# A change to a kernel

A Trainium2 kernel in raw Bass. Each change is traced through the code before it is run; then its result is given, and at the end why.

## The inputs

From the reference program:

~~~python
kernel_name = 'mk_seq_postln_d2_jaxref_r4_4c2688'
~~~

The reference program's inputs, by name, type and shape:

~~~text
L0_attn_x: float32 [2, 1024, 512]
L0_attn_Wk: float32 [512, 512]
L0_attn_Wv: float32 [512, 512]
L0_attn_Wr: float32 [512, 512]
L0_attn_Wo: float32 [512, 512]
L0_attn_time_decay: float32 [16, 32]
L0_attn_time_first: float32 [16, 32]
L0_ffn_SU_ug: float32 [512]
L0_ffn_SU_dp: float32 [2048]
L0_ffn_Wscale_ug: float32 [4096]
L0_ffn_Wscale_dp: float32 [512]
L0_ffn_W_up: float32 [2048, 512]
L0_ffn_W_gate: float32 [2048, 512]
L0_ffn_W_down: float32 [512, 2048]
L1_attn_qkv_w: float32 [1536, 512]
L1_attn_qkv_b: float32 [1536]
L1_attn_out_w: float32 [512, 512]
L1_attn_out_b: float32 [512]
L1_ffn_router_w: float32 [8, 512]
L1_ffn_shared_gate: float32 [352, 512]
L1_ffn_shared_up: float32 [352, 512]
L1_ffn_shared_down: float32 [512, 352]
L1_ffn_w_gate: float32 [8, 352, 512]
L1_ffn_w_up: float32 [8, 352, 512]
L1_ffn_w_down: float32 [8, 512, 352]
~~~

## The kernel

This version passes the check below. Parts that the changes do not touch are left out, as marked.

~~~python
# ... lines 1 to 3 stand in the diff
from concourse import mybir
ALU = mybir.AluOpType
ACT = mybir.ActivationFunctionType
AX = mybir.AxisListType
F32 = mybir.dt.float32
F32R = mybir.dt.float32r
BF16 = mybir.dt.bfloat16
U32 = mybir.dt.uint32
P = 128
C = 512
KT = C // P
# ... lines 15 to 17 left out
TB = 512
NB = TOKENS // TB
TT = TB // P
# ... lines 21 to 24 left out
def at_least(eng, sem, value):
    if isinstance(value, int) and value <= 0:
        return
    eng.wait_ge(sem, value)
def alone(eng):
    eng.nop(nofuse=True)
class Bench:
    def __init__(self, nc, tag):
        self.nc, self.tag, self.ctx, self.sems = nc, tag, ExitStack(), []
# ... lines 34 to 38 left out
    def sb(self, name, shape, dt=F32):
        return self.ctx.enter_context(self.nc.sbuf_tensor(self.tag + name, shape, dt))
# ... lines 41 to 48 left out
    def sem(self, name):
        self.sems.append(self.nc.alloc_semaphore(self.tag + name))
        return self.sems[-1]
# ... lines 52 to 56 left out
        self.nc.all_engine_barrier()
def f32(ap):
    return ap.bitcast(F32)
def product3(pe, out, lhs, rhs, cut_l, cut_r, first, last, **kw):
    (lh, ll), (rh, rl) = lhs, rhs
    pe.matmul(out, cut_l(ll), cut_r(rh), start=first, stop=False, **kw)
# ... lines 63 to 76 stand in the diff
        self.added = b.sem("ln_added")
        self.stats_taken = b.sem("ln_stats_taken")
        self.mv_taken = b.sem("ln_mv_taken")
        self.veps = b.sem("ln_veps")
        self.rooted = b.sem("ln_rooted")
        self.scaled = b.sem("ln_scaled")
    def rows(self, i, t=0, count=1):
        return bass.ds((i % self.slots) * TT + t if self.slots > 1 else t, count)
    def tile(self, i, t):
        return self.res[:, self.rows(i, t), :].rearrange("p o c -> p (o c)")
    def load(self, eng, i):
        at_least(eng, self.stored, (i - self.slots + 1) * DMA)
        if self.slots > 1 and not (isinstance(i, int) and i == 0):
            eng.wait_ge(self.added, (i - 1) * TT + 1)
        alone(eng)
        eng.dma_start(self.res[:, self.rows(i, 0, TT), :], self.src[:, bass.ds(i * TT, TT), :]).then_inc(self.loaded, DMA)
    def last(self, i):
        return isinstance(i, int) and i == NB - 1
    def store(self, eng, i):
        if self.last(i):
            for t in range(TT):
                eng.wait_ge(self.scaled, i * TT + t + 1)
                eng.dma_start(self.dst[:, i * TT + t, :], self.tile(i, t)).then_inc(self.stored, DMA)
            return
        eng.wait_ge(self.scaled, (i + 1) * TT)
        alone(eng)
        eng.dma_start(self.dst[:, bass.ds(i * TT, TT), :], self.res[:, self.rows(i, 0, TT), :]).then_inc(self.stored, DMA)
    def finish(self, eng):
        eng.wait_ge(self.stored, (NB - 1 + TT) * DMA)
    def prepare(self, pool):
        pool.memset(self.half[:, :], -0.5).then_inc(self.half_set, 1)
    def add(self, dve, i, t, term):
        tile = self.tile(i, t)
        if t == 0:
            dve.wait_ge(self.loaded, (i + 1) * DMA)
        dve.tensor_tensor(tile, term, tile, ALU.add).then_inc(self.added, 1)
        dve.wait_ge(self.added, i * TT + t + 1)
        at_least(dve, self.rooted, i)
        alone(dve)
        dve.bn_stats(self.stats[:, t, :], tile).then_inc(self.stats_taken, 1)
# ... lines 117 to 123 stand in the diff
            pool.wait_ge(self.half_set, 1)
        if not self.last(i):
            self.root_tiles(pool, i, 0, TT, i)
            return
        for t in range(TT):
            self.root_tiles(pool, i, t, t + 1, i + t)
    def root_tiles(self, pool, i, lo, hi, before):
        pool.wait_ge(self.mv_taken, i * TT + hi)
        if lo == 0:
            at_least(pool, self.scaled, i * TT)
        alone(pool)
        rstd = self.rstd[:, lo:hi]
# ... lines 136 to 141 stand in the diff
        elif t == TT - 1:
            self.scale_tile(dve, i, t, t + 1)
    def scale_tile(self, dve, i, t, roots):
        tile = self.tile(i, t)
        if self.last(i):
            dve.wait_ge(self.rooted, i + roots)
        elif t == 0:
            dve.wait_ge(self.rooted, i + 1)
        dve.tensor_scalar(tile, tile, self.mv[:, t, 0:1], self.rstd[:, t:t + 1],
# ... lines 151 to 156 stand in the diff
        w = [b.pair(n, [P, KT, C]) for n in ("wk", "wv", "wr", "wo")]
        x_hi, x_lo = b.pair("x", [P, 2, KT, TB])
        rw_hi, rw_lo = b.pair("rw", [P, 2, KT, TB])
        keep = b.sb("keep", [P, NB])
        decay_in = b.sb("decay_in", [P, KT])
# ... lines 162 to 169 stand in the diff
        outp = [b.psum(f"out{s}", [P, C]) for s in range(2)]
        w_loaded = [b.sem(f"w_loaded{s}") for s in range(2)]
        x_loaded, small_loaded = b.sem("x_loaded"), b.sem("small_loaded")
        w_hi_ready, w_lo_ready = b.sem("w_hi_ready"), b.sem("w_lo_ready")
        x_hi_ready, x_lo_ready = b.sem("x_hi_ready"), b.sem("x_lo_ready")
# ... lines 175 to 185 stand in the diff
        @block.sync
        def _(sp):
            def load_x(i):
                at_least(sp, x_hi_ready, i)
                at_least(sp, x_lo_ready, i)
                sp.dma_start(raw_x[:, :, :], x_dram[:, :, bass.ds(i * TB, TB)]).then_inc(x_loaded, DMA)
# ... lines 192 to 218 left out
        def _(pool):
            ln.prepare(pool)
            pool.memset(first[:, :, :], 1.0).then_inc(ones_set, 1)
            def gate(i, m):
                s, j = i * KT + m, m % 2
                pool.wait_ge(rec_ready, s + 1)
                pool.wait_ge(num_ready, s + 1)
                at_least(pool, rw_hi_ready, s - 1)
                pool.tensor_tensor(rw[:, j, :], num[:, j, :], rec[:, j, :], ALU.mult).then_inc(rw_ready, 1)
                pool.wait_ge(rw_hi_ready, s + 1)
# ... lines 229 to 245 stand in the diff
        def _(act):
            def x_high(i):
                act.wait_ge(x_loaded, (i + 1) * DMA)
                at_least(act, proj_done, (i - 1) * KT * PROJ)
                act.activation(x_hi[:, i % 2, :, :], raw_x[:, :, :], ACT.Copy).then_inc(x_hi_ready, 1)
            def w_high(n):
                act.wait_ge(w_loaded[n % 2], (n // 2 + 1) * DMA)
# ... lines 253 to 281 stand in the diff
            w_high(1)
            w_high(2)
            w_high(3)
            act.wait_ge(small_loaded, 3 * DMA)
            act.activation(decay[:, :], decay_in[:, :], ACT.Exp).then_inc(decay_ready, 1)
            act.wait_ge(decay_ready, 1)
            act.activation(decay[:, :], decay[:, :], ACT.Exp, scale=-1.0).then_inc(decay_ready, 1)
# ... lines 289 to 299 stand in the diff
                s, j = i * KT + m, m % 2
                if m == 0:
                    pe.wait_ge(x_hi_ready, i + 1)
                    pe.wait_ge(x_lo_ready, i + 1)
                for n in range(PROJ):
# ... lines 305 to 311 stand in the diff
                                      k == 0, k == KT - 1)
                    mm.then_inc(proj_done, 1)
            def out(i):
                for t in range(TT):
                    if t == 0:
                        pe.wait_ge(rw_hi_ready, (i + 1) * KT)
# ... lines 318 to 328 left out
            def steps(i):
                project(i, 0)
                project(i, 1)
                out(i - 1)
                project(i, 2)
                project(i, 3)
            for i in range(1, NB - 1):
                steps(i)
            for m in range(KT):
                project(NB - 1, m)
            out(NB - 2)
# ... lines 340 to 366 stand in the diff
                at_least(dve, carry_set, s * 2)
                rate = decay[:, m:m + 1].to_broadcast([P, TB])
                dve.tensor_tensor_scan(den[:, j, :], rate, wt[:, j, :], den_carry[:, m:m + 1],
                                       ALU.mult, ALU.add).then_inc(den_ready, 1)
                dve.wait_ge(wv_ready, s + 1)
                at_least(dve, rw_ready, s - 1)
                dve.tensor_tensor_scan(num[:, j, :], rate, wv[:, j, :], num_carry[:, m:m + 1],
                                       ALU.mult, ALU.add).then_inc(num_ready, 1)
                dve.wait_ge(den_ready, s + 1)
                dve.wait_ge(er1_ready, s + 1)
                dve.tensor_scalar(den_carry[:, m:m + 1], den[:, j, TB - 1:TB], keep[:, bass.ds(i, 1)], None, ALU.mult)\
                    .then_inc(carry_set, 1)
                dve.scalar_tensor_tensor(rec[:, j, :], den[:, j, :], 1e-6, er[:, j, :], ALU.add, ALU.mult)\
                    .then_inc(dd_ready, 1)
                dve.wait_ge(num_ready, s + 1)
                dve.tensor_scalar(num_carry[:, m:m + 1], num[:, j, TB - 1:TB], keep[:, bass.ds(i, 1)], None, ALU.mult)\
                    .then_inc(carry_set, 1)
                dve.wait_ge(dd_ready, s + 1)
                dve.reciprocal(rec[:, j, :], rec[:, j, :]).then_inc(rec_ready, 1)
            def add(i):
# ... lines 387 to 428 stand in the diff
def earlier(i, per, n, slots=2):
    return i * per + (max(n - slots + 1, 0) if isinstance(n, int) else n - slots + 1)
def hadamard(n):
    h = np.ones((1, 1), np.int64)
    while h.shape[0] < n:
        h = np.block([[h, h], [h, -h]])
    return h
class Fold:
# ... lines 437 to 439 left out
    def __init__(self, b, down, down_at, z, z_at, banks, had_r):
        self.down_hi, self.down_lo = down
        z_hi, z_lo = z
        self.fly_hi, self.fly_lo = (b.overlay(n, [P, NCH, C], down_at + k * NCH * C * 4)
                                    for k, n in enumerate(("fly_hi", "fly_lo")))
        self.v_hi, self.v_lo = z_hi[:, 0:2, :], z_lo[:, 0:2, :]
        self.folded = b.overlay("folded", [P, 2, C], z_at + 2 * TB * 4)
        self.scale = b.overlay("scale", [P, C], z_at + (KT + 2) * TB * 4)
        self.banks, self.had = banks, had_r
        self.su_in, self.su = b.sb("su_dp_in", [P, NCH]), b.sb("su_dp", [P, NCH])
        self.raw_loaded, self.scale_loaded = b.sem("wd_loaded"), b.sem("scale_loaded")
        self.su_loaded, self.su_ready = b.sem("su_dp_loaded"), b.sem("su_dp_ready")
        self.fly = {"vector": b.sem("fly_vector"), "gpsimd": b.sem("fly_gpsimd")}
        self.v_hi_ready, self.v_lo_ready, self.mixed = b.sem("v_hi_ready"), b.sem("v_lo_ready"), b.sem("fold_mixed")
        self.folded_ready, self.hi_ready, self.lo_ready = b.sem("folded_ready"), b.sem("down_hi_ready"), b.sem("down_lo_ready")
# ... lines 455 to 457 left out
    def load_scale(self, sp, a):
        sp.dma_start(self.scale[:, :], a["Wscale_dp"].partition_broadcast(P)).then_inc(self.scale_loaded, DMA)
    def butterflies(self, eng, who, half):
# ... lines 461 to 464 left out
        src, dst = (t[:, :, cols].rearrange("p (g two h) n -> p g two h n", two=2, h=h)
# ... lines 466 to 474 left out
        eng.tensor_tensor(pick(dst, 0), pick(src, 0), pick(src, 1), ALU.add).then_inc(self.fly[who], 1)
        eng.tensor_tensor(pick(dst, 1), pick(src, 0), pick(src, 1), ALU.subtract).then_inc(self.fly[who], 1)
    def signs(self, act):
        act.wait_ge(self.su_loaded, DMA)
        act.activation(self.su[:, :], self.su_in[:, :], ACT.Copy, scale=float(FF) ** -0.5).then_inc(self.su_ready, 1)
    def pair(self, k):
        return [(2 * k + j, j) for j in range(2)] if 0 <= k < PAIRS else []
    def v_high(self, act, k):
        for c, j in self.pair(k):
# ... lines 484 to 487 left out
            act.activation(self.v_hi[:, j, :], self.fly_lo[:, c, :], ACT.Copy).then_inc(self.v_hi_ready, 1)
    def v_low(self, dve, k):
        for c, j in self.pair(k):
            at_least(dve, self.mixed, c - 1)
            dve.wait_ge(self.v_hi_ready, c + 1)
            dve.tensor_tensor(self.v_lo[:, j, :], self.fly_lo[:, c, :], f32(self.v_hi[:, j, :]), ALU.subtract)\
# ... lines 494 to 501 left out
    def fold(self, dve, k):
        for c, j in self.pair(k):
# ... lines 504 to 508 left out
            dve.scalar_tensor_tensor(self.folded[:, j, :], self.banks[j][:, :], self.su[:, c:c + 1], self.scale[:, :],
                                     ALU.mult, ALU.mult).then_inc(self.folded_ready, 1)
    def high(self, act, k):
        for c, j in self.pair(k):
            act.wait_ge(self.folded_ready, c + 1)
            act.activation(self.down_hi[:, c, :], self.folded[:, j, :], ACT.Copy).then_inc(self.hi_ready, 1)
    def low(self, pool, k):
        for c, j in self.pair(k):
            pool.wait_ge(self.folded_ready, c + 1)
            pool.wait_ge(self.hi_ready, c + 1)
            pool.tensor_tensor(self.down_lo[:, c, :], self.folded[:, j, :], f32(self.down_hi[:, c, :]), ALU.subtract)\
                .then_inc(self.lo_ready, 1)
def feed_forward(nc, a, src, dst, ident_in):
    with Bench(nc, "ff_") as b:
# ... lines 523 to 528 left out
        x_hi, x_lo = b.pair("x", [P, KT, TB])
# ... lines 530 to 546 left out
        z_hi_ready, z_lo_ready, x_hi_ready, x_lo_ready = (
            b.sem(n) for n in ("z_hi_ready", "z_lo_ready", "x_hi_ready", "x_lo_ready"))
# ... lines 549 to 551 left out
        ln = LayerNorm(b, src, dst)
# ... lines 553 to 555 left out
        GATE, UP = 0, 1
        def chunks(eng, i, steps, end=PAIRS):
            if isinstance(i, int) and i == 0:
                for q in range(end):
                    steps(q, q * 2)
                return
            steps(0, 0)
            with eng.Fori(1, end) as q:
                steps(q, q * 2)
# ... lines 565 to 567 left out
        def _(sp):
            def stage(i):
                at_least(sp, aux_done, i * R)
                sp.dma_start(turned_in[:, :, :], src.rearrange("(t p) c -> p t c", p=P)[:, bass.ds(i * TT, TT), :])\
                    .then_inc(staged, DMA)
            def block_steps(i, more):
                def steps(n):
                    for j in range(2):
                        at_least(sp, w_hi_ready, i * NCH + n + j - 1)
                        at_least(sp, w_lo_ready, i * NCH + n + j - 1)
                        sp.dma_start(raw[:, j], a["Wug"][n + j]).then_inc(w_loaded[j], DMA)
                steps(0)
                if isinstance(i, int) and i == 0:
                    fold.load(sp, a)
                steps(2)
# ... lines 583 to 590 left out
                with sp.Fori(2, PAIRS) as q:
                    steps(q * 2)
# ... lines 593 to 604 left out
        def _(pool):
            ln.prepare(pool)
            def w_low(s, j):
                pool.wait_ge(w_hi_ready, s + 1)
                at_least(pool, ug_done, 2 * (s - 1))
                pool.tensor_tensor(w[j][1][:, :, :, :], raw[:, j], f32(w[j][0][:, :, :, :]), ALU.subtract)\
                    .then_inc(w_lo_ready, 1)
            def block_steps(i, more):
                def steps(q, n):
                    for j in range(2):
                        k = fold_pair(i, n + j)
                        if k is not None:
                            fold.low(pool, k - 2)
                        w_low(i * NCH + n + j + 2, j)
                        if k is not None and k < 0:
                            fold.butterflies(pool, "gpsimd", n + j)
                chunks(pool, i, steps, PAIRS if more else PAIRS - 1)
# ... lines 622 to 632 left out
        def _(act):
            def z_high(i):
                act.wait_ge(flown, (i + 1) * 4)
                for k in range(KT):
                    act.activation(z_hi[:, k, :], fly[0][:, k, :], ACT.Copy).then_inc(z_hi_ready, 1)
            def x_high(i):
                act.wait_ge(z_lo_ready, (i + 1) * KT)
                for m in range(KT):
                    act.wait_ge(aux_done, i * R + KT + m + 1)
                    act.activation(x_hi[:, m, :], aux[m % 2][:, :], ACT.Copy).then_inc(x_hi_ready, 1)
            def w_high(pair, j):
                act.wait_ge(w_loaded[j], (pair + 1) * DMA)
                at_least(act, ug_done, 2 * (2 * pair + j - 1))
                act.activation(w[j][0][:, :, :, :], raw[:, j], ACT.Copy).then_inc(w_hi_ready, 1)
            def block_steps(i, more):
                def steps(q, n, ahead=True):
                    for j in range(2):
                        k = fold_pair(i, n + j)
                        if k is not None:
                            fold.high(act, k - 2)
                        act.wait_ge(ug_done, (i * NCH + n + j) * 2 + 1)
                        at_least(act, h_lo_ready, i * NCH + n + j - 1)
                        act.activation(hf[:, j, :], gate[j][:, :], ACT.Silu,
                                       scale=sc[:, GATE, bass.ds(n + j, 1)]).then_inc(g_ready, 1)
                        if ahead:
                            w_high(i * PAIRS + q + 1, j)
                        act.wait_ge(hf_ready, i * NCH + n + j + 1)
                        if isinstance(n, int) and n + j == 0:
                            at_least(act, down_done, i * TT)
                        act.activation(h_hi[:, bass.ds(n + j, 1), :], hf[:, j:j + 1, :], ACT.Copy).then_inc(h_hi_ready, 1)
                        if k is not None:
                            fold.v_high(act, k)
                if more:
                    chunks(act, i, steps)
# ... lines 667 to 669 left out
                else:
                    chunks(act, i, steps, PAIRS - 1)
                    steps(PAIRS - 1, NCH - 2, False)
# ... lines 673 to 676 left out
            act.activation(had_r[:, :], had[:, :], ACT.Copy).then_inc(had_ready, 1)
            act.activation(sc[:, :, :], sc_in[:, :, :], ACT.Copy, scale=float(C) ** -0.5).then_inc(sc_ready, 1)
# ... lines 679 to 689 left out
        def _(pe):
            def turn(i, k):
                if k == 0:
                    pe.wait_ge(staged, (i + 1) * DMA)
                if k < 2:
                    at_least(pe, x_hi_ready, i * KT)
                    at_least(pe, x_lo_ready, i * KT)
# ... lines 697 to 701 left out
            def mix(i, m):
                if m < 2:
                    pe.wait_ge(signed, (i + 1) * KT)
                else:
                    pe.wait_ge(x_hi_ready, i * KT + m - 1)
                    pe.wait_ge(x_lo_ready, i * KT + m - 1)
# ... lines 708 to 711 left out
            def down_part(i, t, first, last):
                if first == 0:
                    at_least(pe, ln.added, earlier(i, TT, t))
                for n in range(first, last):
# ... lines 716 to 725 left out
                if last == NCH:
                    mm.then_inc(down_done, 1)
            def block_steps(i, more):
                def steps(q, n):
                    for j in range(2):
                        s = i * NCH + n + j
                        pe.wait_ge(w_hi_ready, s + 1)
                        pe.wait_ge(w_lo_ready, s + 1)
                        for which, bank, read in ((GATE, gate, g_ready), (UP, up, hf_ready)):
                            at_least(pe, read, earlier(i, NCH, n + j))
                            for k in range(KT):
                                mm = product3(pe, bank[j][:, :], w[j], (x_hi, x_lo),
                                              lambda u: u[:, which, k, :], lambda u: u[:, k, :], k == 0, k == KT - 1)
                            mm.then_inc(ug_done, 1)
                        if fold_pair(i, n + j) is not None:
                            fold.mix(pe, n + j - Fold.START - 1)
                pe.wait_ge(x_hi_ready, (i + 1) * KT)
                pe.wait_ge(x_lo_ready, (i + 1) * KT)
                chunks(pe, i, steps)
                for t in range(TT):
                    if not more:
                        down_part(i, t, 0, NCH)
                    elif t < TT - 1:
# ... lines 749 to 771 left out
        def _(dve):
            def sign(i, k):
                dve.wait_ge(aux_done, i * R + k + 1)
                dve.tensor_scalar(fly[0][:, k, :], aux[k % 2][:, :], su[:, k:k + 1], None, ALU.mult).then_inc(signed, 1)
            def butterflies(i):
                assert KT == 4
                dve.wait_ge(signed, (i + 1) * KT)
                for lev in range(2):
                    src, dst = (fly[(lev + n) % 2][:, :, :].rearrange("p (g two e) n -> p g two e n", two=2, e=1 << lev)
                                for n in range(2))
                    for n, op in enumerate((ALU.add, ALU.subtract)):
                        dve.tensor_tensor(dst[:, :, n], src[:, :, 0], src[:, :, 1], op).then_inc(flown, 1)
                    dve.wait_ge(flown, i * 4 + (lev + 1) * 2)
                for k in range(KT):
                    dve.wait_ge(z_hi_ready, i * KT + k + 1)
                    dve.tensor_tensor(z_lo[:, k, :], fly[0][:, k, :], f32(z_hi[:, k, :]), ALU.subtract)\
                        .then_inc(z_lo_ready, 1)
            def x_low(i):
                for m in range(KT):
                    dve.wait_ge(x_hi_ready, i * KT + m + 1)
                    dve.tensor_tensor(x_lo[:, m, :], aux[m % 2][:, :], f32(x_hi[:, m, :]), ALU.subtract)\
                        .then_inc(x_lo_ready, 1)
            def add(i, t):
                dve.wait_ge(down_done, i * TT + t + 1)
                ln.add(dve, i, t, dn[t % 2][:, :])
            def block_steps(i, more):
                def steps(q, n):
                    for j in range(2):
                        s = i * NCH + n + j
                        k = fold_pair(i, n + j)
                        if k is not None:
                            fold.fold(dve, k - 2)
                        dve.wait_ge(g_ready, s + 1)
                        dve.wait_ge(ug_done, s * 2 + 2)
                        dve.scalar_tensor_tensor(hf[:, j, :], up[j][:, :], sc[:, UP, bass.ds(n + j, 1)], hf[:, j, :],
                                                 ALU.mult, ALU.mult).then_inc(hf_ready, 1)
                        dve.wait_ge(h_hi_ready, s + 1)
                        dve.wait_ge(hf_ready, s + 1)
                        dve.tensor_tensor(h_lo[:, bass.ds(n + j, 1), :], hf[:, j:j + 1, :],
                                          f32(h_hi[:, bass.ds(n + j, 1), :]), ALU.subtract).then_inc(h_lo_ready, 1)
                        if k is not None:
                            fold.v_low(dve, k)
                        if k is not None and k < 0:
                            fold.butterflies(dve, "vector", n + j)
                chunks(dve, i, steps)
# ... lines 817 to 819 left out
                for t in range(TT):
                    add(i, t)
# ... lines 822 to 826 left out
                    if more and t == 2:
                        x_low(i + 1)
                for t in range(TT):
                    ln.scale(dve, i, t)
# ... lines 831 to 834 left out
            x_low(0)
# ... lines 836 to 840 left out
HEADS, HD = 16, 32
HG = P // HD
UNITS = BATCHES * HEADS // HG
SCALE = HD ** -0.5
# ... lines 845 to 847 left out
PIECES = [(h, qt, lo, min(lo + TB, (qt + 1) * P))
          for h in range(HG) for qt in range(QT) for lo in range(0, (qt + 1) * P, TB)]
NP = len(PIECES)
class Maxima:
    def __init__(self, b, q_parts, k_parts, v_in):
        self.q_parts, self.k_parts, self.v_in = q_parts, k_parts, v_in
        self.qp, self.kp, self.vv = [], [], []
        for _ in range(SLOTS - 1):
            self.add_slot(b)
        self.loaded = [b.sem(f"loaded{s}") for s in range(SLOTS)]
        self.tops = b.sb("tops", [P, HG, QT])
        self.tops2 = b.sb("tops2", [P, HG, QT - TT])
        self.neg_hi, self.neg_lo = b.pair("neg", [HG * QT, P])
        self.ident, self.mask = b.sb("ident", [P, P]), b.sb("mask", [P, P])
        self.ident_b, self.mask_b = b.sb("ident_b", [P, P], BF16), b.sb("mask_b", [P, P], BF16)
        self.bank = [b.psum(f"mx{s}", [P, TB]) for s in range(2)]
        self.small_loaded, self.mask_ready, self.ones_set = (b.sem(n) for n in ("small_loaded", "mask_ready", "ones_set"))
        self.piece_done, self.piece_read, self.tops_ready, self.tops_turned = (
            b.sem(n) for n in ("piece_done", "piece_read", "tops_ready", "tops_turned"))
        self.neg_hi_ready, self.neg_lo_ready = b.sem("neg_hi_ready"), b.sem("neg_lo_ready")
        self.rows_loaded = b.sem("rows_loaded")
# ... lines 869 to 877 left out
    def load_part(self, sp, u, n):
        j = u % SLOTS
        if n == self.LOADS - 1:
            dst, source = self.vv[j][:, :, :], self.v_in[u].rearrange("(t p) c -> p t c", p=P)
        else:
            stack, parts, order = ((self.qp, self.q_parts, (0, 1, 0)), (self.kp, self.k_parts, (0, 0, 1)))[n // 3]
            dst = f32(stack[j][(n % 3) * HD:(n % 3 + 1) * HD, :, :])
            source = parts[order[n % 3]][u * P:(u + 1) * P, :].rearrange("(h d) t -> d h t", h=HG)
        sp.dma_start(dst, source).then_inc(self.loaded[j], DMA)
# ... lines 887 to 896 left out
    def mask_bf16(self, act):
        act.wait_ge(self.small_loaded, 2 * DMA)
        act.activation(self.ident_b[:, :], self.ident[:, :], ACT.Copy).then_inc(self.mask_ready, 1)
        act.activation(self.mask_b[:, :], self.mask[:, :], ACT.Copy).then_inc(self.mask_ready, 1)
    def piece(self, pe, u, j, c, n):
        h, qt, lo, hi = PIECES[n]
        last = hi == (qt + 1) * P
# ... lines 904 to 914 left out
    def top(self, dve, u, n):
        h, qt, lo, hi = PIECES[n]
# ... lines 917 to 920 left out
        dve.reduce_max(out, self.bank[n % len(self.bank)][:, 0:hi - lo], AX.X).then_inc(self.piece_read, 1)
# ... lines 922 to 933 left out
    def negate_low(self, dve, u):
        dve.wait_ge(self.neg_hi_ready, u + 1)
        dve.scalar_tensor_tensor(self.neg_lo[:, :], self.bank[0][0:HG * QT, 0:P], -1.0, f32(self.neg_hi[:, :]),
                                 ALU.mult, ALU.subtract).then_inc(self.neg_lo_ready, 1)
def qkv(nc, a, src, q_parts, k_parts, v_out, mx):
    NQK = 2 * KT
    N = NQK + TT
    assert N * KT == NP
    with Bench(nc, "qkv_") as b:
        ident = b.sb("ident", [P, P])
        turned_in = b.sb("turned_in", [P, TT, C])
        x_hi, x_lo = b.pair("x", [P, KT, TB])
        raw_w = [b.sb(f"raw_w{s}", [P, KT, C]) for s in range(2)]
        w = [b.pair(n, [P, KT, C]) for n in ("wq", "wk", "wv")]
        bias = b.sb("bias", [P, NQK])
# ... lines 949 to 958 left out
        turned, x_hi_ready, x_lo_ready = b.sem("turned"), b.sem("x_hi_ready"), b.sem("x_lo_ready")
# ... lines 960 to 966 left out
        def _(sp):
# ... lines 968 to 972 left out
            for n in range(3):
                if n == 2:
                    sp.dma_start(bias[:, :], a["qk_bias"]).then_inc(small_loaded, DMA)
# ... lines 976 to 981 left out
            def block_steps(i, more, unit_in=None):
# ... lines 983 to 986 left out
                for n in range(NQK):
                    j = n % 2
                    for part, ready, outs in ((part_hi, hi_ready, 0), (part_lo, lo_ready, 1)):
                        dst = (q_parts if n < KT else k_parts)[outs]
# ... lines 991 to 1030 left out
        def _(act):
            def x_high(i):
                at_least(act, done, i * N)
                for k in range(KT):
                    act.wait_ge(turned, i * KT + k + 1)
                    act.activation(x_hi[:, k, :], aux[k][:, :], ACT.Copy).then_inc(x_hi_ready, 1)
            x_high(0)
            for n in range(3):
                act.wait_ge(w_loaded[n % 2], (n // 2 + 1) * DMA)
                act.activation(w[n][0][:, :, :], raw_w[n % 2][:, :, :], ACT.Copy).then_inc(w_hi_ready, 1)
            def block_steps(i, more):
                for n in range(NQK):
# ... lines 1043 to 1045 left out
                    act.activation(part_hi[:, j, :], whole[:, j, :], ACT.Copy).then_inc(hi_ready, 1)
# ... lines 1047 to 1055 left out
        def _(pe):
# ... lines 1057 to 1076 left out
            def block_steps(i, more):
                for n in range(NQK):
# ... lines 1079 to 1081 left out
                    for k in range(KT):
                        if n == 0:
                            pe.wait_ge(x_lo_ready, i * KT + k + 1)
# ... lines 1085 to 1113 left out
        def _(dve):
            def x_low(i):
                at_least(dve, done, i * N)
                for k in range(KT):
                    dve.wait_ge(x_hi_ready, i * KT + k + 1)
                    dve.tensor_tensor(x_lo[:, k, :], aux[k][:, :], f32(x_hi[:, k, :]), ALU.subtract)\
                        .then_inc(x_lo_ready, 1)
# ... lines 1121 to 1130 left out
            def block_steps(i, more):
                cols = (i % (NB // BATCHES)) * TB
                for n in range(NQK):
# ... lines 1134 to 1137 left out
                    dve.scalar_tensor_tensor(whole[:, j, :], bank[j][:, :], bias[:, n:n + 1],
                                             rope[:, bass.ds(cols, TB)], ALU.add, ALU.mult).then_inc(whole_ready, 1)
                for t in range(TT):
# ... lines 1141 to 1143 left out
                    dve.tensor_tensor(v_sb[:, t % 2, :], bank[t % 2][:, :], v_bias[:, :], ALU.add).then_inc(v_ready, 1)
# ... lines 1145 to 1152 left out
class OutWeights:
    def __init__(self, b):
        self.raw = b.sb("raw", [P, KT, C])
        self.w = b.pair("w", [P, KT, C])
        self.bias = b.sb("bias", [P, C])
        self.loaded, self.bias_loaded = b.sem("loaded"), b.sem("bias_loaded")
        self.hi_ready, self.lo_ready = b.sem("hi_ready"), b.sem("lo_ready")
    def load(self, sp, a):
        sp.dma_start(self.raw[:, :, :], a["outT"].rearrange("(k p) c -> p k c", p=P)).then_inc(self.loaded, DMA)
        sp.dma_start(self.bias[:, :], a["out_bias"].partition_broadcast(P)).then_inc(self.bias_loaded, DMA)
    def high(self, act):
        act.wait_ge(self.loaded, DMA)
        act.activation(self.w[0][:, :, :], self.raw[:, :, :], ACT.Copy).then_inc(self.hi_ready, 1)
# ... lines 1166 to 1169 left out
def attend(nc, a, o_out, mx, ow):
# ... lines 1171 to 1181 left out
    with Bench(nc, "at_") as b:
# ... lines 1183 to 1189 left out
        num, den = b.psum("num", [P, TB]), b.psum("den", [P, TB])
# ... lines 1191 to 1201 left out
        ENDS = [s for s in range(NS) if s == NS - 1 or STEPS[s + 1][0] != STEPS[s][0]]
# ... lines 1203 to 1243 left out
        def _(act):
            def copy_out(u, qc):
                act.wait_ge(pv_done, u * NS + ENDS[qc] + 1)
                at_least(act, o_stored[qc], u * DMA)
                act.activation(den_sb[:, qc, :], den[:, :], ACT.Copy).then_inc(copied, 1)
                act.activation(num_sb[:, qc, :], num[:, :], ACT.Copy).then_inc(copied, 1)
            def body(u, j, c, more):
                for s in range(NS):
                    off = diag(s) or 0
                    at_least(act, pv_done, u * NS + max(s - LAG, 0))
                    for h in range(HG):
                        act.wait_ge(scores_done, (u * NS + s) * HG + h + 1)
                        act.activation(pt[:, s % PT, h, off:TB], st[(s * HG + h) % ST][:, off:TB], ACT.Exp,
                                       scale=SCALE).then_inc(exp_done, 1)
# ... lines 1258 to 1265 left out
        def _(pe):
# ... lines 1267 to 1276 left out
            def pv(u, j, s, between):
# ... lines 1278 to 1284 left out
                first, last = kt == 0, s in ENDS
# ... lines 1286 to 1315 left out
        def _(dve):
# ... lines 1317 to 1321 left out
            def divide(u, qc):
# ... lines 1323 to 1325 left out
                dve.tensor_tensor(num_sb[:, qc, :], num_sb[:, qc, :], den_sb[:, qc, :], ALU.mult).then_inc(divided, 1)
# ... lines 1327 to 1335 left out
def attend_out(nc, a, src, dst, o_in, ow):
    with Bench(nc, "ao_") as b:
        w, bias = ow.w, ow.bias
# ... lines 1339 to 1343 left out
        ln = LayerNorm(b, src, dst, slots=2)
# ... lines 1345 to 1375 left out
        def _(act):
            def o_high(i):
                act.wait_ge(o_loaded, (i + 1) * DMA)
                at_least(act, done, (i - 1) * TT)
                for k in range(KT):
                    act.activation(o_hi[:, i % 2, k, :], raw_o[:, i % 2, k, :], ACT.Copy).then_inc(o_hi_ready, 1)
# ... lines 1382 to 1402 left out
        def _(dve):
# ... lines 1404 to 1408 left out
            def add(i):
                for t in range(TT):
# ... lines 1411 to 1414 left out
                    dve.tensor_tensor(tile, tile, bias[:, :], ALU.add).then_inc(biased_ready, 1)
# ... lines 1416 to 1418 left out
            def scale(i):
                for t in range(TT):
                    ln.scale(dve, i, t)
# ... lines 1422 to 1452 left out
def experts(nc, a, src, dst):
    with Bench(nc, "ex_") as b:
        ident = b.sb("ident", [P, P])
        turned_in = b.sb("turned_in", [P, TT, C])
        x_hi, x_lo = b.pair("x", [P, KT, TB])
# ... lines 1458 to 1482 left out
        turned, x_hi_ready, x_lo_ready, x_bf_ready = (b.sem(n) for n in ("turned", "x_hi_ready", "x_lo_ready", "x_bf_ready"))
# ... lines 1484 to 1490 left out
        ln = LayerNorm(b, src, dst)
# ... lines 1492 to 1531 left out
        def _(pool):
            def x_narrow(i):
                pool.wait_ge(x_hi_ready, (i + 1) * KT)
                pool.wait_ge(x_lo_ready, (i + 1) * KT)
                at_least(pool, gu_done, i * NC)
                pool.tensor_tensor(x_bf[:, :, :], f32(x_hi[:, :, :]), f32(x_lo[:, :, :]), ALU.add).then_inc(x_bf_ready, 1)
            def block_steps(i, more):
                pool.wait_ge(ln.loaded, (i + 1) * DMA)
                pool.tensor_tensor(ln.res[:, :, :], ln.res[:, :, :], ln.res[:, :, :], ALU.add).then_inc(doubled, 1)
# ... lines 1541 to 1550 left out
        def _(act):
            def x_high(i):
# ... lines 1553 to 1555 left out
                for k in range(KT):
                    act.wait_ge(turned, i * KT + k + 1)
                    act.activation(x_hi[:, k, :], aux[k % 2][:, :], ACT.Copy).then_inc(x_hi_ready, 1)
# ... lines 1559 to 1562 left out
            def shared(i):
                for m in range(NM):
# ... lines 1565 to 1574 left out
                    act.activation(sh_hi[0:rows, m, :], sh[0:rows, m % 2, :], ACT.Copy).then_inc(sh_hi_ready, 1)
# ... lines 1576 to 1588 left out
            def take_gu(e, slot):
                act.wait_ge(gu_loaded[slot], ((e + 1) // 2 + 1) * DMA)
                act.activation(e_gu[:, bass.ds(e, 1)], raw_gu[:, slot:slot + 1], ACT.Copy).then_inc(gu_cast, 1)
            def block_steps(i, cast, more):
# ... lines 1593 to 1595 left out
                act.activation(weight[:, :, :], weight[:, :, :], ACT.Exp).then_inc(raised, 1)
# ... lines 1597 to 1606 left out
            act.activation(sg_hi[:, :, 0:INNER], raw_gu[:, 0, 0], ACT.Copy).then_inc(sw_hi, 1)
            act.activation(su_hi[:, :, :], raw_gu[:, 0, 1], ACT.Copy).then_inc(sw_hi, 1)
            act.wait_ge(small_loaded, 2 * DMA)
            act.activation(sg_hi[:, :, INNER:], raw_router[:, :, :], ACT.Copy).then_inc(sw_hi, 1)
            act.wait_ge(d_loaded[0], DMA)
            act.activation(sd_hi[:, :, :], raw_d[:, 0], ACT.Copy).then_inc(sw_hi, 1)
# ... lines 1613 to 1618 left out
        def _(pe):
            def turn(i):
                pe.wait_ge(staged, (i + 1) * DMA)
                for k in range(KT):
                    if k < 2:
                        at_least(pe, shifted, i)
                    else:
                        pe.wait_ge(x_lo_ready, i * KT + k - 1)
# ... lines 1627 to 1633 left out
            def shared_gu(i):
                pe.wait_ge(x_hi_ready, (i + 1) * KT)
                pe.wait_ge(x_lo_ready, (i + 1) * KT)
# ... lines 1637 to 1733 left out
        def _(dve):
            def x_low(i):
                for k in range(KT):
                    dve.wait_ge(x_hi_ready, i * KT + k + 1)
                    dve.tensor_tensor(x_lo[:, k, :], aux[k % 2][:, :], f32(x_hi[:, k, :]), ALU.subtract)\
                        .then_inc(x_lo_ready, 1)
# ... lines 1740 to 1750 left out
            def shift(i):
# ... lines 1752 to 1755 left out
                dve.tensor_tensor(weight[:, :, :], logits,
                                  peak[:, :].rearrange("p (t o) -> p t o", o=1).to_broadcast([P, TT, EXPERTS]),
                                  ALU.subtract).then_inc(shifted, 1)
# ... lines 1759 to 1877 left out
def lay_out(d):
    x = d["L0_attn_x"].reshape(TOKENS, C)
    scale = d["L0_ffn_Wscale_ug"]
# ... lines 1881 to 1920 left out
~~~

## The check

Each version is built for the chip and then run in the instruction-level simulator with its race detector on. The run must end, and the outputs must be finite and agree with the reference within bounds. A version can fail by a data race, a semaphore race, a deadlock, NaN or inf, wrong values, a read of memory that it has not written, or a refusal by the build. The simulator fills memory that was never written with NaN and refuses most reads of bytes that still belong to an earlier tile. The race detector takes semaphore waits and drains, with what follows from them, as order. Queue order serves between TensorE's matmuls and transposes, except in the row-tile case below; on another engine it does not order a compute instruction's write after an earlier compute instruction's read, whatever the distance. It also counts as data races, when nothing orders them, two engines on one PSUM bank and 32-partition quadrant, reads included; two matmuls from different row tiles of one tiling mode into one bank and quadrant; and two Pool instructions in which different Q7 cores both read or both write the same 16 partitions, the cores being counted from each operand's start partition. A wait on an engine's compute instruction covers its earlier compute instructions. Most reads of SBUF or PSUM bytes last written under another tensor's name are refused, padding included.

## Change 1, to the kernel above

~~~diff
--- before.py
+++ after.py
@@ -1,3 +1,4 @@
+import math
 from contextlib import ExitStack
 import numpy as np
 import concourse.bass as bass
@@ -63,14 +64,16 @@
     pe.matmul(out, cut_l(lh), cut_r(rl), start=False, stop=False, **kw)
     return pe.matmul(out, cut_l(lh), cut_r(rh), start=False, stop=last, **kw)
 class LayerNorm:
-    def __init__(self, b, src, dst, slots=1):
-        self.slots = slots
+    def __init__(self, b, src, dst, slots=1, act_scales=False):
+        self.slots, self.act_scales = slots, act_scales
         self.src, self.dst = (d.rearrange("(t p) c -> p t c", p=P) for d in (src, dst))
         self.res = b.sb("ln_res", [P, slots * TT, C])
         self.stats = b.sb("ln_stats", [P, TT, 6])
         self.mv = b.sb("ln_mv", [P, TT, 2])
         self.rstd = b.sb("ln_rstd", [P, TT])
         self.half = b.sb("ln_half", [P, TT])
+        self.shift = b.sb("ln_shift", [P, TT])
+        self.shift_ready = b.sem("ln_shift_ready")
         self.half_set = b.sem("ln_half_set")
         self.loaded = b.sem("ln_loaded")
         self.stored = b.sem("ln_stored")
@@ -117,7 +120,7 @@
         dve.wait_ge(self.stats_taken, i * TT + t + 1)
         alone(dve)
         dve.bn_aggr(self.mv[:, t, :], self.stats[:, t, :]).then_inc(self.mv_taken, 1)
-        if self.last(i) and t:
+        if self.last(i) and t and not self.act_scales:
             self.scale_tile(dve, i, t - 1, t)
     def root(self, pool, i):
         if isinstance(i, int) and i == 0:
@@ -136,6 +139,20 @@
         pool.tensor_scalar(rstd, self.mv[:, lo:hi, 1], EPS, None, ALU.add).then_inc(self.veps, 1)
         pool.wait_ge(self.veps, before + 1)
         pool.tensor_tensor(rstd, rstd, self.half[:, lo:hi], ALU.pow).then_inc(self.rooted, 1)
+        if self.act_scales:
+            shift = self.shift[:, lo:hi]
+            pool.wait_ge(self.rooted, before + 1)
+            pool.tensor_tensor(shift, self.mv[:, lo:hi, 0], rstd, ALU.mult).then_inc(self.shift_ready, 1)
+            pool.wait_ge(self.shift_ready, before * 2 + 1)
+            pool.tensor_scalar(shift, shift, -1.0, None, ALU.mult).then_inc(self.shift_ready, 1)
+    def scale_act(self, act, i, t):
+        tile = self.tile(i, t)
+        if self.last(i):
+            act.wait_ge(self.shift_ready, (i + t + 1) * 2)
+        elif t == 0:
+            act.wait_ge(self.shift_ready, (i + 1) * 2)
+        act.activation(tile, tile, ACT.Identity, bias=self.shift[:, t:t + 1], scale=self.rstd[:, t:t + 1])\
+            .then_inc(self.scaled, 1)
     def scale(self, dve, i, t):
         if not self.last(i):
             self.scale_tile(dve, i, t, 0)
@@ -151,6 +168,7 @@
                           ALU.subtract, ALU.mult).then_inc(self.scaled, 1)
 def time_mix(nc, a, dst):
     PROJ = 3
+    HIGHEST, LOWEST = math.exp(10.0), math.exp(-10.0)
     with Bench(nc, "tm_") as b:
         raw_w = [b.sb(f"raw_w{s}", [P, KT, C]) for s in range(2)]
         raw_x = b.sb("raw_x", [P, KT, TB])
@@ -162,8 +180,8 @@
         decay = b.sb("decay", [P, KT])
         first_in = b.sb("first_in", [P, KT])
         first = b.sb("first", [P, KT, NB])
-        kc, wt, wv, er, den, num, rec, rw = (
-            b.sb(n, [P, 2, TB]) for n in ("kc", "wt", "wv", "er", "den", "num", "rec", "rw"))
+        wt, wv, er, den, num, rec, rw = (
+            b.sb(n, [P, 2, TB]) for n in ("wt", "wv", "er", "den", "num", "rec", "rw"))
         den_carry = b.sb("den_carry", [P, KT])
         num_carry = b.sb("num_carry", [P, KT])
         proj = [[b.psum(f"proj{n}{s}", [P, TB]) for s in range(2)] for n in "kvr"]
@@ -175,11 +193,11 @@
         decay_ready, first_ready = b.sem("decay_ready"), b.sem("first_ready")
         ones_set, carry_set = b.sem("ones_set"), b.sem("carry_set")
         zero_set, proj_done, out_done = b.sem("zero_set"), b.sem("proj_done"), b.sem("out_done")
-        kc_ready, wt_ready, wt_first, wv_ready = (b.sem(n) for n in ("kc_ready", "wt_ready", "wt_first", "wv_ready"))
+        wt_ready, clipped, wt_first, wv_ready = (b.sem(n) for n in ("wt_ready", "clipped", "wt_first", "wv_ready"))
         er_ready, er1_ready, den_ready, num_ready = (b.sem(n) for n in ("er_ready", "er1_ready", "den_ready", "num_ready"))
         dd_ready, rec_ready, rw_ready = b.sem("dd_ready"), b.sem("rec_ready"), b.sem("rw_ready")
         rw_hi_ready, rw_lo_ready = b.sem("rw_hi_ready"), b.sem("rw_lo_ready")
-        ln = LayerNorm(b, a["x"], dst, slots=2)
+        ln = LayerNorm(b, a["x"], dst, slots=2, act_scales=True)
         w_dram = [a[n].rearrange("(k p) c -> p k c", p=P) for n in ("WkT", "WvT", "WrT", "WoT")]
         x_dram = a["xT"].rearrange("(k p) t -> p k t", p=P)
         block = b.block()
@@ -229,17 +247,24 @@
                 pool.wait_ge(rw_ready, s + 1)
                 pool.tensor_tensor(rw_lo[:, i % 2, m, :], rw[:, j, :], f32(rw_hi[:, i % 2, m, :]), ALU.subtract)\
                     .then_inc(rw_lo_ready, 1)
-            def steps(i, norm):
+            def x_low(i):
+                pool.wait_ge(x_hi_ready, i + 1)
+                pool.tensor_tensor(x_lo[:, i % 2, :, :], raw_x[:, :, :], f32(x_hi[:, i % 2, :, :]), ALU.subtract)\
+                    .then_inc(x_lo_ready, 1)
+            def steps(i, norm, more):
+                if more:
+                    x_low(i + 1)
                 gate(i, 0)
                 if norm:
                     ln.root(pool, i - 1)
                 for m in range(1, KT):
                     gate(i, m)
-            steps(0, False)
-            steps(1, True)
+            x_low(0)
+            steps(0, False, True)
+            steps(1, True, True)
             with pool.Fori(2, NB - 1) as i:
-                steps(i, True)
-            steps(NB - 1, False)
+                steps(i, True, True)
+            steps(NB - 1, False, False)
             ln.root(pool, NB - 2)
             ln.root(pool, NB - 1)
         @block.scalar
@@ -253,29 +278,42 @@
                 act.activation(w[n][0][:, :, :], raw_w[n % 2][:, :, :], ACT.Copy).then_inc(w_hi_ready, 1)
             def exps(i, m):
                 s, j = i * KT + m, m % 2
-                act.wait_ge(kc_ready, s + 1)
+                act.wait_ge(proj_done, s * PROJ + 1)
                 at_least(act, den_ready, s - 1)
                 at_least(act, wv_ready, s - 1)
-                act.activation(wt[:, j, :], kc[:, j, :], ACT.Exp).then_inc(wt_ready, 1)
+                act.activation(wt[:, j, :], proj[0][j][:, :], ACT.Exp).then_inc(wt_ready, 1)
                 act.wait_ge(proj_done, (s + 1) * PROJ)
                 at_least(act, dd_ready, s - 1)
                 act.activation(er[:, j, :], proj[2][j][:, :], ACT.Exp, scale=-1.0).then_inc(er_ready, 1)
+            def plus_one(i, m):
+                s, j = i * KT + m, m % 2
+                act.wait_ge(er_ready, s + 1)
+                act.activation(er[:, j, :], er[:, j, :], ACT.Copy, bias=1.0).then_inc(er1_ready, 1)
             def high(i, m):
                 s, j = i * KT + m, m % 2
                 act.wait_ge(rw_ready, s + 1)
                 if m == 0:
                     at_least(act, out_done, (i - 1) * TT)
                 act.activation(rw_hi[:, i % 2, m, :], rw[:, j, :], ACT.Copy).then_inc(rw_hi_ready, 1)
-            def steps(i, more):
+            def scale(i):
+                for t in range(TT):
+                    ln.scale_act(act, i, t)
+            def steps(i, norm, more):
                 exps(i, 0)
                 if more:
                     x_high(i + 1)
+                plus_one(i, 0)
                 exps(i, 1)
                 high(i, 0)
+                plus_one(i, 1)
                 exps(i, 2)
                 high(i, 1)
+                plus_one(i, 2)
                 exps(i, 3)
                 high(i, 2)
+                plus_one(i, 3)
+                if norm:
+                    scale(i - 1)
                 high(i, 3)
             x_high(0)
             w_high(0)
@@ -289,11 +327,13 @@
             act.wait_ge(ones_set, 1)
             for i in range(0, NB, NB // BATCHES):
                 act.activation(first[:, :, i], first_in[:, :], ACT.Exp).then_inc(first_ready, 1)
-            steps(0, True)
-            steps(1, True)
+            steps(0, False, True)
+            steps(1, True, True)
             with act.Fori(2, NB - 1) as i:
-                steps(i, True)
-            steps(NB - 1, False)
+                steps(i, True, True)
+            steps(NB - 1, False, False)
+            scale(NB - 2)
+            scale(NB - 1)
         @block.tensor
         def _(pe):
             def project(i, m):
@@ -305,7 +345,7 @@
                     if isinstance(i, int) and s == 0:
                         pe.wait_ge(w_hi_ready, n + 1)
                         pe.wait_ge(w_lo_ready, n + 1)
-                    at_least(pe, (kc_ready, wv_ready, er_ready)[n], s - 1)
+                    at_least(pe, (wt_ready, wv_ready, er_ready)[n], s - 1)
                     for k in range(KT):
                         mm = product3(pe, proj[n][j][:, :], w[n], (x_hi, x_lo),
                                       lambda t: t[:, k, m * P:(m + 1) * P], lambda t: t[:, i % 2, k, :],
@@ -340,27 +380,19 @@
             out(NB - 1)
         @block.vector
         def _(dve):
-            def x_low(i):
-                dve.wait_ge(x_hi_ready, i + 1)
-                dve.tensor_tensor(x_lo[:, i % 2, :, :], raw_x[:, :, :], f32(x_hi[:, i % 2, :, :]), ALU.subtract)\
-                    .then_inc(x_lo_ready, 1)
             def w_low(n):
                 dve.wait_ge(w_hi_ready, n + 1)
                 dve.tensor_tensor(w[n][1][:, :, :], raw_w[n % 2][:, :, :], f32(w[n][0][:, :, :]), ALU.subtract)\
                     .then_inc(w_lo_ready, 1)
             def clip(i, m):
                 s, j = i * KT + m, m % 2
-                dve.wait_ge(proj_done, s * PROJ + 1)
-                at_least(dve, wt_ready, s - 1)
-                dve.tensor_scalar(kc[:, j, :], proj[0][j][:, :], 10.0, -10.0, ALU.min, ALU.max)\
-                    .then_inc(kc_ready, 1)
+                dve.wait_ge(wt_ready, s + 1)
+                dve.tensor_scalar(wt[:, j, :], wt[:, j, :], HIGHEST, LOWEST, ALU.min, ALU.max).then_inc(clipped, 1)
             def chain(i, m):
                 s, j = i * KT + m, m % 2
-                dve.wait_ge(wt_ready, s + 1)
+                dve.wait_ge(clipped, s + 1)
                 dve.tensor_tensor(wt[:, j, 0:1], wt[:, j, 0:1], first[:, m, bass.ds(i, 1)], ALU.mult)\
                     .then_inc(wt_first, 1)
-                dve.wait_ge(er_ready, s + 1)
-                dve.tensor_scalar(er[:, j, :], er[:, j, :], 1.0, None, ALU.add).then_inc(er1_ready, 1)
                 dve.wait_ge(wt_first, s + 1)
                 dve.wait_ge(proj_done, s * PROJ + 2)
                 dve.tensor_tensor(wv[:, j, :], proj[1][j][:, :], wt[:, j, :], ALU.mult).then_inc(wv_ready, 1)
@@ -387,42 +419,32 @@
                 for t in range(TT):
                     dve.wait_ge(out_done, i * TT + t + 1)
                     ln.add(dve, i, t, outp[t % 2][:, :])
-            def steps(i, norm, more):
+            def steps(i, norm):
                 clip(i, 0)
+                chain(i, 0)
                 clip(i, 1)
-                chain(i, 0)
-                if more:
-                    x_low(i + 1)
                 if norm:
                     add(i - 1)
+                chain(i, 1)
                 clip(i, 2)
-                chain(i, 1)
+                chain(i, 2)
                 clip(i, 3)
-                chain(i, 2)
                 chain(i, 3)
-                if norm:
-                    scale(i - 1)
-            def scale(i):
-                for t in range(TT):
-                    ln.scale(dve, i, t)
             dve.memset(den_carry[:, :], 0.0)
             dve.memset(num_carry[:, :], 0.0).then_inc(zero_set, 1)
-            x_low(0)
             for n in range(4):
                 w_low(n)
             dve.wait_ge(zero_set, 1)
             dve.wait_ge(decay_ready, 2)
             dve.wait_ge(first_ready, BATCHES)
             dve.wait_ge(small_loaded, 3 * DMA)
-            steps(0, False, True)
-            steps(1, True, True)
+            steps(0, False)
+            steps(1, True)
             with dve.Fori(2, NB - 1) as i:
-                steps(i, True, True)
-            steps(NB - 1, False, False)
+                steps(i, True)
+            steps(NB - 1, False)
             add(NB - 2)
-            scale(NB - 2)
             add(NB - 1)
-            scale(NB - 1)
 FF = 2048
 NCH = FF // P
 PAIRS = NCH // 2
~~~

### Trace

1. The hunks in order.
   - `import math`.
   - `LayerNorm` gains `act_scales`, `shift` [P, TT] and semaphore `shift_ready`.
   - `add` skips its interleaved `scale_tile` in the last block under `act_scales`.
   - `root_tiles` gains two Pool instructions: one reads `mv` column 0 and `rstd` and writes `shift`, the other negates `shift`. `scale_act` is new on ScalarE.
   - `time_mix`: constants `HIGHEST`, `LOWEST`; `kc` goes; `kc_ready` becomes `clipped`; `ln` gets `act_scales=True`.
   - Pool takes `x_low`.
   - ScalarE takes the exp straight from `proj[0][j]`, `plus_one` on `er`, and `scale`.
   - PE frees `proj[0]` on `wt_ready`.
   - VectorE clips `wt` in place, loses `x_low`, the `er` addition and `scale`, and reorders `steps`.

2. Space: `kc` frees 2*512*4 = 4096 bytes per partition, while `shift` adds 16 bytes of data to each LayerNorm. Growth is small, and no PSUM tensor is added.

3. The `wt` path. For step s, `exps` waits `proj_done >= 3s+1`, so the first projection is finished. The slot j was last used at s-2, and `at_least(act, den_ready, s - 1)` with `at_least(act, wv_ready, s - 1)` covers its two readers, the scan and the multiply. At s=2 both waits are for 1, which is the end of step 0's use. `clip` waits `wt_ready, s + 1`, `chain` waits `clipped, s + 1`, and the multiply waits `wt_first`. Every read after a write on VectorE has its wait. PE rewrites `proj[0][j]` after `at_least(pe, (wt_ready, wv_ready, er_ready)[n], s - 1)`, which at s=2 means exp 0 has read the bank. The path is ordered.

4. Does clipping after exp alter values? min(exp(k), e^10) and max with e^-10 equal exp of the clipped k, exp being monotone. An inf on the way would need k above about 88. The input generator is left out, so this remains a small open risk, not a finding.

5. The `er` path. `plus_one` waits `er_ready, s + 1` on its own engine, adds 1.0 in place, and increments `er1_ready`. VectorE waits `er1_ready, s + 1` before `rec` reads `er`. The next exp into the slot waits `dd_ready, s - 1`, which lies behind that read and so behind the `plus_one` too. A Copy with constant bias is an addition of a constant, which the Trainium skill's ScalarE page lists among that engine's operations. `Identity` with [P, 1] bias and scale fits the pointer operands that page gives to ACTIVATE.

6. `x_low` on Pool. It waits `x_hi_ready, i + 1`. That `x_high(i)` waited `proj_done >= (i-1)*12`, so the matmuls of block i-2, last readers of `x_lo[i % 2]`, are done. For block 2 that value is 12: block 0 is finished. SP reloads `raw_x` after `x_lo_ready`. All operands are SBUF, so Pool may touch them.

7. Can the queues lock? In block i, ScalarE runs exps 0, `x_high(i+1)`, plus_one 0, exps 1, then high 0. Pool starts with `x_low(i+1)`, which needs only that `x_high`. VectorE `chain(i, 0)` needs `er1_ready`, given by plus_one 0 before ScalarE blocks on `rw_ready`. `add(i-1)` needs `out(i-1)`, which needs `high(i-1, 3)` from the previous trip. ScalarE's `scale(i-1)` needs the root that Pool performs after `gate(i, 0)`, and this needs `add(i-1)`, queued after `clip(i, 1)`, whose exp is already issued. No cycle shows. SP's order is left out.

8. Counts of `shift_ready`. Each `root_tiles` adds 2, and `before` is the number of earlier calls. Block 0 waits 1 inside and ends at 2; `scale_act(0)` waits 2. For the last block `before = i + t`, ending at (i+t+1)*2, which is what `scale_act` waits for. Pool's writes to `rstd` and `shift` wait `scaled >= i*TT`, so ScalarE has finished reading the earlier block. These counts agree.

9. Who may overwrite `mv` while the new Pool instruction reads it? The new read is `pool.tensor_tensor(shift, self.mv[:, lo:hi, 0], rstd, ALU.mult)`, issued after `pool.wait_ge(self.rooted, before + 1)`, so it comes after the increment of `rooted`. The writer is VectorE's `dve.bn_aggr(self.mv[:, t, :], ...)` of the next block, held by `at_least(dve, self.rooted, i)` and `stats_taken`. The semaphore `rooted` covers the older variance read by `pool.tensor_scalar(rstd, self.mv[:, lo:hi, 1], ...)`, which precedes it, but not the later mean read.

10. Does another chain cover it in a middle trip? Take block 5's `add(5)` in trip 6. It waits `out_done` for `out(5)`, which waits `rw_hi_ready >= 24`. That needs Pool's `rw_ready` from `gate(5, 3)`, and Pool issued it after `ln.root(pool, 4)`. A wait on an engine's compute instruction covers its earlier compute instructions, so the `mv` read for block 4 is finished before `bn_aggr` of block 5. Middle trips close.

11. The tail differs. Pool ends with `steps(NB - 1, False, False)`, then `ln.root(pool, NB - 2)`, then `ln.root(pool, NB - 1)`. All gates of block NB-1 now precede the root of NB-2, so the first tile of `out(NB-1)` can finish without that root. VectorE ends with `add(NB - 2)` and `add(NB - 1)` directly adjoining; `scale(NB - 2)`, which stood between them, is removed.

12. In `add(NB-1)`, t=0, the waits, besides VectorE's own on `added`, are these:
   - `out_done >= (NB-1)*4+1`, behind gates that precede the root;
   - `loaded >= NB*DMA`, whose load waits `stored >= (NB-2)*DMA`, that is the store of block NB-3, and an `added` count from VectorE itself;
   - `rooted >= NB-1`, met by the `pow` of root NB-2;
   - `stats_taken`, VectorE's own.

   None covers the first `shift` multiply of root NB-2. After `pow` increments `rooted`, Pool reads `mv[:, 0:4, 0]` while VectorE proceeds through `bn_stats` to `bn_aggr`, which writes `mv[:, 0, :]`, mean included. The bytes overlap on two engines with no order.

13. Could the time taken by `bn_stats` save it? The short Pool multiply may well finish first, so the values could come out right, but the detector takes waits and drains as order, not durations. The `alone(dve)` nop waits for nothing on Pool. ScalarE's `scale(NB-2)` waits on `shift_ready`, but VectorE waits on none of its results in this tail.

14. Weighing. The overflow of exp depends on unseen inputs, and no deadlock shows. The fault that stands is the write of `mv` by `bn_aggr` of block NB-1 against Pool's mean read for block NB-2. It needs no particular schedule to be unordered, since no semaphore path joins the two. The forecast is a data race on `ln_mv` in the tail of `time_mix`.

Verdict before the run: it fails with a data race (chance of passing: 8 in 100).

### Result

The version failed with a data race.

~~~text
RaceCondition: Single-core race (core 0)
WRITE(tm_ln_mv) without proper synchronization with prior op READ(tm_ln_mv) which is Pool instruction #54, but this WRITE is only synchronized with Pool instructions through #53.
Prior Instruction I-267 :  PL TensorTensor wait:S[tm_ln_rooted]>=3 out=[dt.float32@tm_ln_shift_set:[[4, 128], [1, 4]]] in=[dt.float32@tm_ln_mv_set:[[8, 128], [2, 4]], dt.float32@tm_ln_rstd_set:[[4, 128], [1, 4]]] op=AluOpType.mult  update:S[tm_ln_shift_ready]++1
Current Instruction I-1842 : DVE BNStatsAggregate out=[dt.float32@tm_ln_mv_set:[[8, 128], [1, 2]]] in=[dt.float32@tm_ln_stats_set:[[24, 128], [1, 6]]]  update:S[tm_ln_mv_taken]++1
~~~

## Trying a fix

Steps 9 to 12 found it. Pool #54 reading `tm_ln_mv` is the `shift` multiply; its wait `rooted>=3` is `before + 1` for block 2, so NB - 2 is 2. DVE I-1842 is `bn_aggr`, ordered only through #53, the `pow`.

~~~diff
--- before.py
+++ after.py
@@ -115,5 +115,8 @@
         dve.tensor_tensor(tile, term, tile, ALU.add).then_inc(self.added, 1)
         dve.wait_ge(self.added, i * TT + t + 1)
-        at_least(dve, self.rooted, i)
+        if self.act_scales:
+            at_least(dve, self.shift_ready, i * 2)
+        else:
+            at_least(dve, self.rooted, i)
         alone(dve)
         dve.bn_stats(self.stats[:, t, :], tile).then_inc(self.stats_taken, 1)
~~~

Block i - 1 leaves `shift_ready` at 2i, so the new wait in `add` covers both `mv` reads before `bn_aggr`. Later increments follow `mv_taken`, hence the wait. Root i - 1 needs nothing from `add(i)`, so no cycle appears. LayerNorms without `act_scales` keep `rooted`. No space is added. The main risks left are a second fault hidden by the first and overflow of the unclipped exp. Chance of passing: 86 in 100.

The patched version passed the check.

The pass confirms that ordering `bn_aggr` behind block i - 1's `shift` instructions is enough; the patched version was not run on a chip. It cures the fault. The count `i * 2` also waits for the negation, which does not read `mv`; `i * 2 - 1` would cover the mean read. The wait could also stand directly before `bn_aggr`; neither variant was run. The try's sentence that later increments follow the wait is too wide: in the last block the root of tile t may raise `shift_ready` before the wait of tile t + 1. Those increments are ordered after the ones that the wait counts, so they are safe.

## Why change 1 failed

The check decides: a wait on an engine's compute instruction covers that instruction and its earlier compute instructions, never later ones. In the original, Pool took only the variance, ahead of the `rooted` increment; the mean was read by VectorE's own `tensor_scalar`, covered by the later `stats_taken` wait.

The Trainium skill's architecture page calls unsynchronised access by two engines a real hazard: a late Pool read would take the next block's mean. No chip run shows it.

The trace in hindsight. The forecast was right, and step 12 decided it: `rooted >= NB-1` is "met by the `pow` of root NB-2".

Step 10 is false in its example, "Take block 5's `add(5)` in trip 6". With NB 4, inferred from the message and the tail pairing, blocks are 0 to 3 and `Fori(2, NB - 1)` makes one trip, 2. There `add(1)` needs `rw_hi_ready` >= 8, whose last gate follows `root(pool, 0)`, so its conclusion stands.

Step 13's timing remark was a guess. Step 4's overflow doubt, for the inputs checked, and step 7's left-out SP order are settled for the simulator by the patched version's pass.

To carry over. When a change adds a read of a buffer after the instruction whose semaphore frees that buffer, check that the overwriting write is ordered behind the new read, by its own wait or through other waits, and check the tail separately, where later work no longer supplies the order.
